# A change to a kernel

A Trainium2 kernel in raw Bass. Each change is traced through the code before it is run; then its result is given, and at the end why.

## The inputs

From the reference program:

~~~python
kernel_name = 'mk_seq_preln_d1_jaxref_r4_6d8ef3'
~~~

The reference program's inputs, by name, type and shape:

~~~text
L0_attn_x: float32 [8, 512, 512]
L0_attn_Wq: float32 [512, 512]
L0_attn_Wk: float32 [128, 512]
L0_attn_Wv: float32 [128, 512]
L0_attn_memory: float32 [128, 128]
L0_attn_memory_norm: float32 [128, 1]
L0_attn_memory_weight: float32 [1]
L0_ffn_router_w: float32 [16, 512]
L0_ffn_e_bias: float32 [16]
L0_ffn_gate_up_proj: float32 [16, 384, 512]
L0_ffn_down_proj: float32 [16, 512, 192]
L0_ffn_shared_gate_w: float32 [192, 512]
L0_ffn_shared_up_w: float32 [192, 512]
L0_ffn_shared_down_w: float32 [512, 192]
~~~

## The kernel

This version passes the check below. Parts that the changes do not touch are left out, as marked.

~~~python
from contextlib import ExitStack
import numpy as np
import concourse.bass as bass
from concourse import mybir
ALU = mybir.AluOpType
ACT = mybir.ActivationFunctionType
F32 = mybir.dt.float32
BF16 = mybir.dt.bfloat16
U32 = mybir.dt.uint32
I32 = mybir.dt.int32
AX_X = mybir.AxisListType.X
P = 128
D = 512
DC = D // P
SEQ = 512
NQ = 4
NH = 8
DH = 16
UT = 256
EPS = 1e-5
E = 16
K = 4
I = 192
# ... lines 24 to 26 left out
RW = 529
CW = D
# ... lines 29 to 34 stand in the diff
    return stride, E * stride
def attention(nc, T, io, shared, keep, scratch):
    x, wq, wk, wv, memory, memory_norm, memory_weight, router_w, e_bias = io
    NU = T // UT
    ctx = ExitStack()
    def sb(name, shape, dt=F32):
        return ctx.enter_context(nc.sbuf_tensor(name, shape, dt))
# ... lines 42 to 49 stand in the diff
    before = sb("before", [P, P], BF16)
    ones = sb("ones", [P, P], BF16)
    gate = sb("gate", [P, 4])
    half = sb("half", [P, 2])
    x_sb = sb("x_sb", [P, 2, 2, D])
    xn = sb("xn", [P, 2, D])
    xnT = sb("xnT", [P, DC, UT])
    stats = sb("stats", [P, 2, 6])
    mv = sb("mv", [P, 2, 2])
    rs = sb("rs", [P, 4, 2])
    qf = sb("qf", [P, NQ + 1, UT])
    rest = sb("rest", [P, NQ + 1, UT])
# ... lines 62 to 68 stand in the diff
    ks = sb("ks", [P, 4, SEQ], BF16)
    vs = sb("vs", [P, 4, 4, 32])
    prob = sb("prob", [P, 4, NQ, SEQ])
    mx = sb("mx", [P, 2, 16])
    mb = sb("mb", [P, 2, 2, 16], BF16)
    mT = sb("mT", [32, 2, P], BF16)
# ... lines 75 to 78 left out
    x2 = sb("x2", [P, 2, D])
# ... lines 80 to 83 left out
    mv2 = sb("mv2", [P, 2, 2])
    rs2 = sb("rs2", [P, 4, 2])
# ... lines 86 to 96 left out
    ps_max = ctx.enter_context(nc.psum_tensor("ps_max", [P, 2, 2, SEQ], F32))
    ps_exp = ctx.enter_context(nc.psum_tensor("ps_exp", [P, 2, SEQ], F32))
    ps_pv = ctx.enter_context(nc.psum_tensor("ps_pv", [P, SEQ], F32))
    ps_misc = ctx.enter_context(nc.psum_tensor("ps_misc", [P, SEQ], F32))
    misc_b = ps_misc[:, :].bitcast(BF16)
    identf, iota16, iotap, ebase, cnt, zero = (keep[k] for k in ("identf", "iota16", "iotap", "ebase", "cnt", "zero"))
    QK, XM, SUM, XN2, XS = (scratch[k] for k in ("QK", "XM", "SUM", "XN2", "XS"))
    X2 = SUM[0][0:T].rearrange("(u t p) d -> u t p d", t=2, p=P)
    s_w = sem("s_weights")
# ... lines 106 to 113 left out
    s_mv = sem("s_mean_var")
    s_rst = sem("s_rstd_steps")
    s_rstd = sem("s_rstd")
    s_xn = sem("s_xn")
    s_xnTp = sem("s_xnT_in_psum")
    s_xnT = sem("s_xnT")
    s_proj = sem("s_proj_in_psum")
    s_qf = sem("s_qkv_in_sbuf")
    s_v = sem("s_v")
    s_eq = sem("s_exp_q")
    s_eq1 = sem("s_exp_q_minus_1")
    s_sig = sem("s_sigma")
# ... lines 126 to 132 stand in the diff
    s_xmst = sem("s_xm_stored")
    s_stage = [sem(f"s_head_staged{k}") for k in range(4)]
# ... lines 135 to 139 left out
    s_mT = sem("s_maxT")
    s_mrow = [sem(f"s_max_rows{k}") for k in range(4)]
# ... lines 142 to 148 left out
    s_o = sem("s_o")
    s_misc = sem("s_misc_free")
# ... lines 151 to 157 left out
    s_mv2 = sem("s_mean_var2")
    s_rst2 = sem("s_rstd2_steps")
    s_rstd2 = sem("s_rstd2")
    s_xn2 = sem("s_xn2")
# ... lines 162 to 176 left out
    ROUTER = 13
    SLOTS = 6
# ... lines 179 to 188 stand in the diff
                with eng.Fori(0, repeats) as r:
# ... lines 190 to 208 stand in the diff
        return lo <= g < hi if isinstance(g, int) else True
    NG = 4 * NB
    block = ctx.enter_context(nc.Block())
    @block.sync
    def _(sp):
        def wait(s, n):
# ... lines 215 to 221 stand in the diff
            sp.dma_start(x_sb[:, bass.ds(a % 2, 1)], rows[:, bass.ds(a, 1), :, :]).then_inc(s_x, 16)
        def stage_head(b, k, g):
            if not (isinstance(g, int) and g < 4):
# ... lines 225 to 227 left out
            src = QK[bass.ds(b, 1), k]
            q = src[:, 0:NQ].rearrange("o q r t -> (o r) q t")
            kk = src[:, NQ].rearrange("o r t -> (o r) t")
            for to, n in ((0, 3), (3, 2), (5, 1)):
# ... lines 232 to 242 stand in the diff
                    wait(s_x2, 2 * c)
                wait(s_xmst, 16 * c + 16)
                sp.dma_start(xm_sb[:], XM[bass.ds(c, 1)].rearrange("o t p d -> (o p) t d")).then_inc(s_xml, 16)
            if a is not None:
                if not (isinstance(a, int) and a == 0):
                    store_xm(a - 1)
# ... lines 249 to 256 stand in the diff
            sp.dma_start(X2[bass.ds(c, 1)].rearrange("o t p d -> (o p) t d"), x2[:]).then_inc(s_x2st, 16)
        def store_xn2(c):
            wait(s_xn2, 2 * c + 2)
# ... lines 260 to 289 stand in the diff
        sp.dma_start(iotap[:], scratch["c_iotap"]).then_inc(s_const, 16)
        sp.dma_start(rest[:, 0, 0:P], scratch["c_before"]).then_inc(s_const, 16)
        sp.dma_start(gate[:, 0:1], memory_weight.partition_broadcast(P)).then_inc(s_const, 16)
# ... lines 293 to 306 stand in the diff
    def _(pool):
        def wait(s, n):
            pool.wait_ge(s, n)
            pool.sem_inc(s_plg, 1)
        def copy(out, in_):
            return pool.tensor_scalar(out, in_, 1.0, 0.0, ALU.mult, ALU.add)
# ... lines 313 to 325 left out
        def rstd(u, mv_, rs_, ready, steps, done):
# ... lines 327 to 331 left out
            wait(steps, 5 * u + 2)
            pool.tensor_tensor(rs_[:, 2, :], rs_[:, 0, :], rs_[:, 1, :], ALU.mult).then_inc(steps, 1)
            wait(steps, 5 * u + 3)
            pool.tensor_tensor(rs_[:, 2, :], rs_[:, 2, :], rs_[:, 1, :], ALU.mult).then_inc(steps, 1)
            wait(steps, 5 * u + 4)
# ... lines 337 to 359 stand in the diff
            if k == 0:
                wait(s_v, 2 * (b // 2) + 2)
            src = v_all[:, bass.ds((b // 2) * 4, 4), bass.ds((b % 2) * 4 * DH + k * DH, DH)]
            pool.tensor_copy(vs[:, k, :, 0:DH], src).then_inc(s_vs, 1)
        def scatter(c):
            wait(s_slot, c + 1)
            wait(s_xn2, 2 * c + 2)
            for t in range(2):
                for j in range(K):
# ... lines 369 to 432 stand in the diff
                               ACT.Copy).then_inc(s_xn2T, 1)
            def exp_logits():
# ... lines 435 to 445 stand in the diff
                    act.wait_ge(s_sc, n + 1)
                    if q == 0 and not (isinstance(g, int) and g < 3):
                        act.wait_ge(s_pv, 4 * g + s - 11)
                    act.activation(prob[:, s, q], ps_exp[:, q % 2], ACT.Exp, scale=SCALE).then_inc(s_exp, 1)
            def oT_out(g):
                act.wait_ge(s_pv, 4 * g - 8)
                if not (isinstance(g, int) and g == 3):
                    act.wait_ge(s_otp, g - 3)
                act.activation(oT[:], ps_pv[:], ACT.Copy).then_inc(s_oT, 1)
            def mT_out(g, k):
                act.wait_ge(s_mTp, g)
                if not (isinstance(g, int) and g < 3):
# ... lines 458 to 478 stand in the diff
        dve.memset(ks[ROWS:ROWS + 32, :, :], 1.0).then_inc(s_cst, 1)
        dve.memset(cnt[:], 0.0).then_inc(s_cst, 1)
        dve.wait_ge(s_gate, 1)
        dve.tensor_scalar(gate[:, 2:3], gate[:, 1:2], 1.0, None, ALU.add).then_inc(s_gate, 1)
# ... lines 483 to 489 left out
        dve.tensor_copy(identb[:], identf[:]).then_inc(s_cst, 1)
        dve.tensor_copy(before[:], rest[:, 0, 0:P]).then_inc(s_cst, 1)
        dve.tensor_scalar(tokf[:, 0:1], iotap[:], 1.0, None, ALU.mult)
        dve.tensor_scalar(tokf[:, 1:2], iotap[:], float(P), None, ALU.add).then_inc(s_tok, 1)
        dve.wait_ge(s_tok, 1)
# ... lines 495 to 543 stand in the diff
                if not (isinstance(c, int) and c == 0):
                    dve.wait_ge(s_x2st, 32 * c)
                for hf in range(2):
                    ring = (2 * (c // 2) + hf) % 8
# ... lines 548 to 554 stand in the diff
                stats_of(c, t, x2[:, t], stats2, mv2, s_bn2, s_mv2)
            def c_norm(t):
# ... lines 557 to 563 stand in the diff
            def router():
                if isinstance(c, int) and c == 0:
                    dve.wait_ge(s_eb, 48)
                dve.wait_ge(s_el, c + 1)
                link(dve.tensor_scalar(rt[:, 2], rt[:, 0], 1.0, None, ALU.add), 1)
                link(dve.reciprocal(rt[:, 1], rt[:, 2]), 2)
                link(dve.tensor_tensor(rt[:, 2], rt[:, 1], eb_sb[:, :].unsqueeze(1).to_broadcast([P, 2, E]), ALU.add), 3)
            def best():
# ... lines 572 to 575 left out
            def chosen():
# ... lines 577 to 589 left out
            def ranks_of():
# ... lines 591 to 594 left out
            def slots():
# ... lines 596 to 598 left out
                link2(dve.tensor_tensor(rk[:, 1], rk[:, 0], ebase[:, :].unsqueeze(1).to_broadcast([P, 2, E]), ALU.add), 4)
                link2(dve.tensor_tensor(mw[:], mk[:], rk[:, 1].unsqueeze(2).to_broadcast([P, 2, K, E]), ALU.mult), 5)
                link2(dve.tensor_reduce(slotf[:], mw[:], AX_X, ALU.add), 6)
                last = isinstance(c, int) and c == NU - 1
                if not (last or isinstance(c, int) and c == 0):
# ... lines 604 to 620 stand in the diff
                if not (isinstance(g, int) and g < 3):
                    dve.wait_ge(s_mTp, g - 2)
                dve.tensor_scalar(mb[:, j, 0], mx[:, j], -1.0, None, ALU.mult).then_inc(s_mh, 1)
                dve.wait_ge(s_mh, g)
                dve.scalar_tensor_tensor(mb[:, j, 1], mx[:, j], -1.0, mb[:, j, 0], ALU.mult, ALU.subtract).then_inc(s_mb, 1)
            def maxima(g, k, s, p):
                dve.wait_ge(s_maxp, 8 * g + 2 * s + p + 1)
                dve.tensor_reduce(mx[:, k % 2, 4 * s + 2 * p:4 * s + 2 * p + 2], ps_max[:, p], AX_X,
                                  ALU.max).then_inc(s_maxd, 1)
            def o_out(g, k):
                v = ps_misc[:, :].rearrange("p (n e) -> p n e", e=32)
                dve.wait_ge(s_otp, g - 2)
                dve.reciprocal(rec[:, :].unsqueeze(2), v[:, :, DH:DH + 1]).then_inc(s_rec, 1)
                dve.wait_ge(s_rec, g - 2)
                kk = (k + 1) % 4
# ... lines 636 to 714 stand in the diff
                set_free(s_xn2T, 2 * c + t + 1)
            def c_logits():
                if isinstance(c, int) and c == 0:
                    pe.wait_ge(s_eb, 48)
                free_misc()
                pe.wait_ge(s_xn2T, 2 * c + 2)
                for t in range(2):
                    for i in range(DC):
                        mm = pe.matmul(ps_misc[:, t * E:(t + 1) * E], xn2T[:, i, t * P:(t + 1) * P], rw_sb[:, i],
# ... lines 724 to 726 left out
            def c_rank():
                free_misc()
                pe.wait_ge(s_mkb, c + 1)
                for to, terms in enumerate((((before, 0),), ((before, 1), (ones, 0)), ((ones, 0), (ones, 1)))):
                    for n, (m, t) in enumerate(terms):
                        mm = pe.matmul(ps_misc[:, to * E:(to + 1) * E], m[:], mkb[:, t], start=(n == 0),
# ... lines 733 to 749 stand in the diff
                if s == 0 and p == 0:
                    pe.wait_ge(s_stage[k], STAGED * (b + 1))
                for i in range(2):
                    st = 2 * p + i
                    mm = pe.matmul(ps_max[:, p, i], qs[0:ROWS, k, s, st * P:(st + 1) * P], ks[0:ROWS, k], start=True,
# ... lines 755 to 767 left out
            def pv(g, kk, t, n):
                pe.wait_ge(s_exp, 4 * n + 4)
                if t == 0:
                    if not (isinstance(g, int) and g == 2):
                        pe.wait_ge(s_oT, g - 2)
                    pe.wait_ge(s_vs, g - 1)
                for q in range(NQ):
                    mm = pe.matmul(ps_pv[32 * q:32 * q + 32, :], vs[:, kk, t], prob[:, t, q], start=(t == 0), stop=(t == 3))
                mm.then_inc(s_pv, 1)
            def max_T(g, k):
                free_misc()
                pe.wait_ge(s_mb, g)
                pe.transpose(misc_b[0:32, 0:P], mb[:, (k + 1) % 2].rearrange("p a n -> p (a n)"), identb[:]).then_inc(s_mTp, 1)
                set_free(s_mT, g)
            def o_T(g):
                free_misc()
                pe.wait_ge(s_oT, g - 2)
                for i in range(4):
# ... lines 786 to 815 stand in the diff
    NT = T // P
# ... lines 817 to 827 left out
    def sb(name, shape, dt=F32):
        return ctx.enter_context(nc.sbuf_tensor(name, shape, dt))
    def sem(name):
        return ctx.enter_context(nc.semaphore(name))
    identf, iota16, iotap, ebase, cnt, zero = (keep[k] for k in ("identf", "iota16", "iotap", "ebase", "cnt", "zero"))
# ... lines 833 to 858 left out
    ps_x = ctx.enter_context(nc.psum_tensor("ps_x", [P, 2, DC, P], F32))
    ps_gu = ctx.enter_context(nc.psum_tensor("ps_gu", [P, 2, D], F32))
    ps_h = ctx.enter_context(nc.psum_tensor("ps_h", [P, DC, P], F32))
    ps_y = ctx.enter_context(nc.psum_tensor("ps_y", [P, 2, D], F32))
# ... lines 863 to 928 left out
        def wait(s, n):
            sp.wait_ge(s, n)
            sp.sem_inc(s_spg, 1)
# ... lines 932 to 971 left out
        first = [Pair(h, 0, h) for h in range(2)]
# ... lines 973 to 982 left out
        def wait(s, n):
            pool.wait_ge(s, n)
            pool.sem_inc(s_plg, 1)
# ... lines 986 to 1021 left out
        def body(before, pair, following, later):
            if before.exists and before.kind == ROUTED:
                add_rows(before)
# ... lines 1025 to 1074 left out
        def body(before, pair, following, later):
            silu(pair)
            if following.exists:
                x_out(following)
            if before.exists and not before.late:
                y_out(before)
            if before.exists and before.kind == SHARED and not before.late:
                store(before)
# ... lines 1083 to 1086 left out
        steps = [0]
# ... lines 1088 to 1253 left out
    NU = T // UT
# ... lines 1255 to 1284 left out
def kept(nc, ctx, T):
    def sb(name, shape, dt=F32):
        return ctx.enter_context(nc.sbuf_tensor(name, shape, dt))
    return {"identf": sb("identf", [P, P]), "iota16": sb("iota16", [P, E]), "iotap": sb("iotap", [P, 1]),
            "ebase": sb("ebase", [P, E]), "cnt": sb("cnt", [P, 1, E]), "zero": sb("zero", [P, RW]),
            "last_rows": sb("last_rows", [P, 2, RW]), "last_slots": sb("last_slots", [P, 2, K], U32),
            "sgu": sb("sgu_sb", [P, DC, 2 * I]), "sdn": sb("sdn_sb", [P, D]), "sdnr": sb("sdnr_sb", [P, D])}
def kernel(L0_attn_x, L0_attn_Wq, L0_attn_Wk, L0_attn_Wv, L0_attn_memory, L0_attn_memory_norm, L0_attn_memory_weight,
# ... lines 1293 to 1300 left out
    B, S, _ = x.shape
# ... lines 1302 to 1329 left out
~~~

## The check

Each version is built for the chip and then run in the instruction-level simulator with its race detector on. The run must end, and the outputs must be finite and agree with the reference within bounds. A version can fail by a data race, a semaphore race, a deadlock, NaN or inf, wrong values, a read of memory that it has not written, or a refusal by the build. The simulator fills memory that was never written with NaN and refuses most reads of bytes that still belong to an earlier tile.

## Change 1, to the kernel above

~~~diff
--- before.py
+++ after.py
@@ -29,6 +29,7 @@
 TOK = D + E
 ROWS = 6 * DH
 MROWS = 2
+MEM = 3
 SCALE = 1.0 / float(np.sqrt(np.float32(DH)))
 def sizes(T):
     stride = T + P
@@ -42,8 +43,7 @@
     def sem(name):
         return ctx.enter_context(nc.semaphore(name))
     w_sb = sb("w_sb", [P, DC, D + 2 * P])
-    mem_sb = sb("mem_sb", [P, P])
-    memn_sb = sb("memn_sb", [P, 1])
+    mem_sb = sb("mem_sb", [P, P + 1])
     rw_sb = sb("rw_sb", [P, DC, E])
     eb_sb = sb("eb_sb", [P, E])
     identb = sb("identb", [P, P], BF16)
@@ -62,7 +62,7 @@
     parts = sb("parts", [P, NQ + 1, PARTS, UT], BF16)
     sg = sb("sg", [P, NQ, UT])
     sig = sb("sig", [P, NQ, UT])
-    rn = sb("rn", [P, 2, 2, NQ])
+    rn = sb("rn", [P, 2, MEM])
     am = sb("am", [P, 2, D])
     v_all = sb("v_all", [P, T // P, P])
     qs = sb("qs", [P, 4, NQ, SEQ], BF16)
@@ -126,7 +126,7 @@
     s_split = sem("s_split_steps")
     s_parts = sem("s_parts")
     s_qk = sem("s_qk_stored")
-    s_den = sem("s_mem_norm_in_psum")
+    s_memw = sem("s_memory_weighted")
     s_rn = sem("s_mem_norm_steps")
     s_amp = sem("s_mem_in_psum")
     s_am = sem("s_mem_read")
@@ -179,10 +179,10 @@
     NB = NU
     PHASES = [(0, None, None, 2), (2, 0, None, 1), (3, 1, None, 2), (5, 3, 0, 1), (6, 4, 1, NU - 7), (NU - 1, NB - 3, NU - 6, 1),
               (None, NB - 2, NU - 5, 1), (None, NB - 1, NU - 4, 1), (None, NB, NU - 3, 1), (None, None, NU - 2, 2)]
-    def phases(eng, body, pair):
+    def phases(eng, body, first, last):
         for a0, b0, c0, repeats in PHASES:
             if b0 is None:
-                pair([[None if i is None else i + n for i in (a0, None, c0)] for n in range(2)])
+                first() if c0 is None else last()
             elif repeats == 1:
                 body(a0, b0, c0)
             else:
@@ -190,19 +190,28 @@
                     body(*(None if i is None else r + i for i in (a0, b0, c0)))
     def heads_of(b):
         return [(k, 4 * b + k) for k in range(4)]
-    MID, END = 0.0, 0.5
-    STAGGER = 6
-    def schedule(a, c, of_a, of_c):
+    PLACES = 32
+    APART_A, APART_C = 26, 10
+    MEM_ROUNDS = [[(0, 0), (0, 1), (0, 2)], [(0, 3), (1, 0), (1, 1)], [(1, 2), (1, 3)]]
+    def schedule(of_a, of_next, of_c):
         def at(place):
-            for of, unit in ((of_a, a), (of_c, c)):
-                for task in of.get(place, []) if unit is not None else []:
+            for table, p in ((of_a, place), (of_next, place - PLACES), (of_c, place)):
+                for task in table.get(p, []):
                     task()
         return at
-    def staggered(ats):
-        for e in range(16 + STAGGER):
-            for place in (MID, END):
-                for n, at in enumerate(ats):
-                    at(e - STAGGER * n + place)
+    def next_of(a):
+        return None if a is None or (isinstance(a, int) and a == NU - 1) else a + 1
+    def ends(tables, apart):
+        for p in range(-PLACES, PLACES + apart * (len(tables) - 1)):
+            for n, table in enumerate(tables):
+                for task in table.get(p - apart * n, []):
+                    task()
+    def early(table):
+        return {p: tasks for p, tasks in table.items() if p < 0}
+    def prologue(of_a):
+        ends([of_a(0), of_a(1), early(of_a(2))], APART_A)
+    def epilogue(of_c):
+        ends([of_c(NU - 2), of_c(NU - 1)], APART_C)
     def xn2_of(c):
         return keep["last_rows"] if isinstance(c, int) and c == NU - 1 else xn2
     def runs(g, lo, hi):
@@ -215,7 +224,7 @@
             sp.wait_ge(s, n)
             sp.sem_inc(s_spg, 1)
         def store_xm(a):
-            wait(s_am, 2 * a + 2)
+            wait(s_am, MEM * a + MEM)
             sp.dma_start(XM[bass.ds(a, 1)].rearrange("o t p d -> (o p) t d"), am[:]).then_inc(s_xmst, 16)
         def load_x(a):
             rows = x.rearrange("(u t p) d -> p u t d", p=P, t=2)
@@ -232,11 +241,6 @@
                 sp.dma_start(qs[to * DH:(to + n) * DH, k], q[0:n * DH]).then_inc(s_stage[k], 16)
             for to, part in enumerate((0, 0, 0, 1, 1, 2)):
                 sp.dma_start(ks[to * DH:(to + 1) * DH, k], kk[part * DH:(part + 1) * DH]).then_inc(s_stage[k], 16)
-        def max_rows(g, k):
-            wait(s_mT, g + 1)
-            for part in range(MROWS):
-                sp.dma_start(qs[ROWS + part:ROWS + part + 1, k].rearrange("p q (s j) -> p (q s) j", j=P),
-                             mT[16 * part:16 * part + 16, k % 2]).then_inc(s_mrow[k], 16)
         def loads(a, b, c):
             if c is not None:
                 if not (isinstance(c, int) and c == 0):
@@ -249,8 +253,9 @@
             elif isinstance(b, int) and b == NB - 2:
                 store_xm(NU - 1)
         def next_x(a):
-            if a is not None and not (isinstance(a, int) and a == NU - 1):
-                wait(s_mv, 2 * a + 2)
+            if next_of(a) is not None:
+                if not (isinstance(a, int) and a == 0):
+                    wait(s_am, MEM * a)
                 load_x(a + 1)
         def store_x2(c):
             wait(s_x2, 2 * c + 2)
@@ -260,30 +265,24 @@
             sp.dma_start(XN2[bass.ds(c, 1)].rearrange("o t p d -> (o p) t d"), xn2_of(c)[:, :, 0:D]).then_inc(s_x2st, 16)
         def body(a, b, c):
             for k, g in heads_of(b):
-                if k == 2:
-                    next_x(a)
-                if k == 1:
-                    loads(a, b, c)
                 if runs(g, 0, NG):
                     stage_head(b, k, g)
-                if runs(g, 2, NG + 2):
-                    max_rows(g - 2, (k + 2) % 4)
-            if c is not None:
+                if k == 0:
+                    loads(a, b, c)
+                if k == 1:
+                    next_x(a)
+                if k == 2 and c is not None:
+                    store_x2(c)
+                    store_xn2(c)
+        def first():
+            next_x(0)
+            next_x(1)
+            store_xm(0)
+        def last():
+            for c in (NU - 2, NU - 1):
+                loads(None, None, c)
                 store_x2(c)
                 store_xn2(c)
-        def pair(units):
-            (a0, _, c0), (a1, _, c1) = units
-            loads(a0, None, c0)
-            if a0 is not None:
-                next_x(a0)
-                loads(a1, None, None)
-                next_x(a1)
-            else:
-                store_x2(c0)
-                loads(None, None, c1)
-                store_xn2(c0)
-                store_x2(c1)
-                store_xn2(c1)
         load_x(0)
         sp.dma_start(identf[:], scratch["c_identf"]).then_inc(s_const, 16)
         sp.dma_start(iota16[:], scratch["c_iota16"]).then_inc(s_const, 16)
@@ -293,14 +292,14 @@
         sp.dma_start(w_sb[:, :, 0:D], wq).then_inc(s_w, 16)
         sp.dma_start(w_sb[:, :, D:D + P], wk).then_inc(s_w, 16)
         sp.dma_start(w_sb[:, :, D + P:], wv).then_inc(s_w, 16)
-        sp.dma_start(mem_sb[:], memory).then_inc(s_w, 16)
-        sp.dma_start(memn_sb[:], memory_norm).then_inc(s_w, 16)
+        sp.dma_start(mem_sb[:, 0:P], memory).then_inc(s_w, 16)
+        sp.dma_start(mem_sb[:, P:P + 1], memory_norm).then_inc(s_w, 16)
         sp.dma_start(rw_sb[:], router_w).then_inc(s_eb, 16)
         sp.dma_start(eb_sb[:], e_bias.partition_broadcast(P)).then_inc(s_eb, 16)
         sp.dma_start(ebase[:], scratch["c_ebase"]).then_inc(s_eb, 16)
         for k in ("sgu", "sdn", "sdnr"):
             sp.dma_start(keep[k][:], shared[k]).then_inc(s_ws, 16)
-        phases(sp, body, pair)
+        phases(sp, body, first, last)
         sp.wait_ge(s_ws, 48)
         sp.wait_ge(s_x2st, 32 * NU)
     @block.gpsimd
@@ -337,23 +336,27 @@
             pool.tensor_scalar(rs_[:, 2, :], rs_[:, 2, :], -0.5, 1.5, ALU.mult, ALU.add).then_inc(steps, 1)
             wait(steps, 5 * u + 5)
             pool.tensor_tensor(rs_[:, 3, :], rs_[:, 1, :], rs_[:, 2, :], ALU.mult).then_inc(done, 1)
-        def split(a):
-            wait(s_qf, 3 * a + 3)
-            if not (isinstance(a, int) and a == 0):
+        def split(a, chunk):
+            wait(s_qf, 3 * a + 2 + chunk)
+            if chunk == 0 and not (isinstance(a, int) and a == 0):
                 wait(s_qk, QK_DMAS * a)
-            copy(parts[:, :, 0], qf[:]).then_inc(s_split, 1)
-            wait(s_split, 3 * a + 1)
-            pool.tensor_tensor(rest[:], qf[:], parts[:, :, 0], ALU.subtract).then_inc(s_split, 1)
-            wait(s_split, 3 * a + 2)
-            copy(parts[:, :, 1], rest[:]).then_inc(s_split, 1)
-            wait(s_split, 3 * a + 3)
-            pool.tensor_tensor(parts[:, :, 2], rest[:], parts[:, :, 1], ALU.subtract).then_inc(s_parts, 1)
+            of = slice(2, NQ + 1) if chunk == 0 else slice(0, 2)
+            copy(parts[:, of, 0], qf[:, of]).then_inc(s_split, 1)
+            wait(s_split, 6 * a + 3 * chunk + 1)
+            pool.tensor_tensor(rest[:, of], qf[:, of], parts[:, of, 0], ALU.subtract).then_inc(s_split, 1)
+            wait(s_split, 6 * a + 3 * chunk + 2)
+            copy(parts[:, of, 1], rest[:, of]).then_inc(s_split, 1)
+            wait(s_split, 6 * a + 3 * chunk + 3)
+            pool.tensor_tensor(parts[:, of, 2], rest[:, of], parts[:, of, 1], ALU.subtract).then_inc(s_parts, 1)
         def store_split(a):
-            wait(s_parts, a + 1)
+            wait(s_parts, 2 * a + 2)
             for h in range(NH):
                 dst = QK[bass.ds(2 * (a // 2) + h // 4, 1), h % 4].rearrange("o q (s d) t -> (o d) (q s) t", d=DH)
                 pool.dma_start(dst[:, :, bass.ds((a % 2) * UT, UT)],
                                parts[h * DH:(h + 1) * DH].rearrange("p q s t -> p (q s) t")).then_inc(s_qk, 16)
+        def elu(a):
+            wait(s_eq, a + 1)
+            pool.tensor_scalar(sg[:], sg[:], 1.0, -1.0, ALU.min, ALU.add).then_inc(s_eq1, 1)
         def stage_v(b, k, g):
             if not (isinstance(g, int) and g < 4):
                 wait(s_pv, 4 * g - 12)
@@ -369,64 +372,62 @@
                     at = slot_now[:, t, j:j + 1]
                     pool.indirect_dma_start(XS, bass.IndirectOffsetOnAxis(ap=at, axis=0), xn2_of(c)[:, t],
                                              None).then_inc(s_sct, 16)
+        def of_a(a):
+            if a is None:
+                return {}
+            return {-10: [lambda: rstd(a, mv, rs, s_mv, s_rst, s_rstd)],
+                    10: [lambda: split(a, 0)], 16: [lambda: split(a, 1), lambda: elu(a), lambda: store_split(a)]}
+        def of_c(c):
+            if c is None:
+                return {}
+            of = {10: [lambda: rstd(c, mv2, rs2, s_mv2, s_rst2, s_rstd2)]}
+            if not (isinstance(c, int) and c == NU - 1):
+                of[31] = [lambda: scatter(c)]
+            return of
         def body(a, b, c):
-            def head_v(k):
-                if b is not None and runs(4 * b + k, 0, NG):
-                    stage_v(b, k, 4 * b + k)
-            head_v(0)
-            head_v(1)
-            if a is not None:
-                rstd(a, mv, rs, s_mv, s_rst, s_rstd)
-            if c is not None:
-                rstd(c, mv2, rs2, s_mv2, s_rst2, s_rstd2)
-            head_v(2)
-            if a is not None:
-                split(a)
-            head_v(3)
-            if a is not None:
-                store_split(a)
-            if c is not None:
-                scatter(c)
-        def pair(units):
-            (a0, _, c0), (a1, _, c1) = units
-            if a0 is not None:
-                for a in (a0, a1):
-                    rstd(a, mv, rs, s_mv, s_rst, s_rstd)
-                for a in (a0, a1):
-                    split(a)
-                    store_split(a)
-            else:
-                for c in (c0, c1):
-                    rstd(c, mv2, rs2, s_mv2, s_rst2, s_rstd2)
-                scatter(c0)
+            at = schedule(of_a(a), of_a(next_of(a)), of_c(c))
+            for k, g in heads_of(b):
+                for p in range(8):
+                    if p == 1 and runs(g, 0, NG):
+                        stage_v(b, k, g)
+                    at(8 * k + p)
         clear_sums()
-        phases(pool, body, pair)
+        phases(pool, body, lambda: prologue(of_a), lambda: epilogue(of_c))
         pool.wait_ge(s_sct, (NU - 1) * 2 * K * 16)
         pool.wait_ge(s_clear, 16 * 3)
     @block.scalar
     def _(act):
         act.wait_ge(s_const, 16 * 5)
         act.activation(gate[:, 1:2], gate[:, 0:1], ACT.Exp, scale=-1.0).then_inc(s_gate, 1)
-        def body(a, b, c):
+        def of_a(a):
+            if a is None:
+                return {}
             def xnT_out(t):
                 act.wait_ge(s_xnTp, 2 * a + t + 1)
                 act.activation(xnT[:, :, t * P:(t + 1) * P], ps_misc[:, :].rearrange("p (c t) -> p c t", c=DC),
                                ACT.Copy).then_inc(s_xnT, 1)
+            def v_out():
+                act.wait_ge(s_proj, 4 * a + 1)
+                act.activation(v_all[:, bass.ds(2 * a, 2)], ps_misc[:, 0:UT].rearrange("p (t f) -> p t f", t=2),
+                               ACT.Copy, scale=gate[:, 3:4]).then_inc(s_v, 1)
             def q_out(j):
-                act.wait_ge(s_proj, 3 * a + j + 1)
-                if j == 0 and not (isinstance(a, int) and a == 0):
-                    act.wait_ge(s_parts, a)
+                act.wait_ge(s_proj, 4 * a + (4, 2)[j])
+                if j == 1 and not (isinstance(a, int) and a == 0):
+                    act.wait_ge(s_parts, 2 * a)
                     act.wait_ge(s_sig, a)
                 act.activation(qf[:, 2 * j:2 * j + 2], ps_misc[:, :].rearrange("p (q t) -> p q t", q=2),
                                ACT.Copy).then_inc(s_qf, 1)
-            def kv_out():
-                act.wait_ge(s_proj, 3 * a + 3)
-                act.activation(v_all[:, bass.ds(2 * a, 2)], ps_misc[:, UT:].rearrange("p (t f) -> p t f", t=2),
-                               ACT.Copy).then_inc(s_v, 1)
+            def k_out():
+                act.wait_ge(s_proj, 4 * a + 3)
                 act.activation(qf[:, NQ], ps_misc[:, 0:UT], ACT.Copy).then_inc(s_qf, 1)
             def exp_q():
                 act.wait_ge(s_qf, 3 * a + 3)
                 act.activation(sg[:], qf[:, 0:NQ], ACT.Exp).then_inc(s_eq, 1)
+            return {-4: [lambda: xnT_out(0)], -2: [lambda: xnT_out(1)], 1: [v_out], 7: [lambda: q_out(1)], 9: [k_out],
+                    15: [lambda: q_out(0)], 16: [exp_q]}
+        def of_c(c):
+            if c is None:
+                return {}
             def xn2T_out(t):
                 act.wait_ge(s_xn2Tp, 2 * c + t + 1)
                 act.activation(xn2T[:, :, t * P:(t + 1) * P], ps_misc[:, :].rearrange("p (c t) -> p c t", c=DC),
@@ -435,11 +436,9 @@
                 act.wait_ge(s_lg, c + 1)
                 act.activation(rt[:, 0], ps_misc[:, 0:2 * E].rearrange("p (t e) -> p t e", t=2), ACT.Exp,
                                scale=-1.0).then_inc(s_el, 1)
-            at = schedule(a, c, {5: [lambda: xnT_out(0)], 6: [lambda: xnT_out(1)], 7 + END: [lambda: q_out(0)],
-                                 8 + END: [lambda: q_out(1)], 9: [kv_out, exp_q]},
-                          {7 + END: [lambda: xn2T_out(0)], 8 + END: [lambda: xn2T_out(1)], 10: [exp_logits]}
-                          if a is None else
-                          {10: [lambda: xn2T_out(0)], 11: [lambda: xn2T_out(1)], 11 + END: [exp_logits]})
+            return {16: [lambda: xn2T_out(0)], 20: [lambda: xn2T_out(1)], 25: [exp_logits]}
+        def body(a, b, c):
+            at = schedule(of_a(a), of_a(next_of(a)), of_c(c))
             def exps(g, s, qs_):
                 for q in qs_:
                     n = 16 * g + 4 * s + q - 32
@@ -458,21 +457,25 @@
                     times = (g - 3) // 4 + 1 if isinstance(g, int) else b + (k == 3)
                     act.wait_ge(s_mrow[(k + 1) % 4], 16 * MROWS * times)
                 act.activation(mT[:, (k + 1) % 2], misc_b[0:32, 0:P], ACT.Copy).then_inc(s_mT, 1)
-            if b is None:
-                return at
+            def max_rows(g, k):
+                act.wait_ge(s_mT, g)
+                for part in range(MROWS):
+                    act.dma_start(qs[ROWS + part:ROWS + part + 1, (k + 3) % 4].rearrange("p q (s j) -> p (q s) j", j=P),
+                                  mT[16 * part:16 * part + 16, (k + 1) % 2]).then_inc(s_mrow[(k + 3) % 4], 16)
             for k, g in heads_of(b):
                 for s in range(4):
-                    if runs(g, 2, NG + 2):
-                        exps(g, s, (0, 1))
-                    at(4 * k + s + MID)
-                    if runs(g, 2, NG + 2):
-                        exps(g, s, (2, 3))
-                    at(4 * k + s + END)
-                    if s == 0 and runs(g, 3, NG + 3):
-                        oT_out(g)
-                    if s == 1 and runs(g, 1, NG + 1):
-                        mT_out(g, k)
-        phases(act, body, lambda units: staggered([body(*unit) for unit in units]))
+                    for half_ in range(2):
+                        p = 2 * s + half_
+                        if runs(g, 2, NG + 2):
+                            exps(g, s, (2 * half_, 2 * half_ + 1))
+                        if p == 0 and runs(g, 3, NG + 3):
+                            oT_out(g)
+                        if p == 4 and runs(g, 1, NG + 1):
+                            max_rows(g, k)
+                        at(8 * k + p)
+                        if p == 3 and runs(g, 1, NG + 1):
+                            mT_out(g, k)
+        phases(act, body, lambda: prologue(of_a), lambda: epilogue(of_c))
     @block.vector
     def _(dve):
         dve.memset(ones[:], 1.0).then_inc(s_cst, 1)
@@ -495,49 +498,51 @@
         dve.wait_ge(s_zero, 1)
         dve.tensor_scalar(zero[:, TOK:TOK + 1].bitcast(U32), iotap[:], float(T), None, ALU.add)
         dve.sem_inc(s_misc, 1)
+        dve.wait_ge(s_w, 16 * 5)
+        dve.tensor_scalar(mem_sb[:, 0:P], mem_sb[:, 0:P], gate[:, 1:2], None, ALU.mult).then_inc(s_memw, 1)
         def gated(s, n):
             dve.wait_ge(s, n)
             dve.sem_inc(s_dvg, 1)
-        def body(a, b, c):
-            def stats_of(u, t, src, st, mv_, bn, done):
-                dve.bn_stats(st[:, t], src).then_inc(bn, 1)
-                gated(bn, 2 * u + t + 1)
-                dve.bn_aggr(mv_[:, t], st[:, t]).then_inc(done, 1)
-            def normalise(u, t, src, out, mv_, rs_, ready, done):
-                dve.wait_ge(ready, u + 1)
-                dve.tensor_scalar(out[:, t, 0:D], src, mv_[:, t, 0:1], rs_[:, 3, t:t + 1], ALU.subtract,
-                                  ALU.mult).then_inc(done, 1)
+        def stats_of(u, t, src, st, mv_, bn, done):
+            dve.bn_stats(st[:, t], src).then_inc(bn, 1)
+            gated(bn, 2 * u + t + 1)
+            dve.bn_aggr(mv_[:, t], st[:, t]).then_inc(done, 1)
+        def of_a(a):
+            if a is None:
+                return {}
             def x_of(t):
                 return x_sb[:, bass.ds(a % 2, 1), t].rearrange("p o d -> p (o d)")
             def a_stats(t):
                 gated(s_x, 16 * a + 16)
                 stats_of(a, t, x_of(t), stats, mv, s_bn, s_mv)
             def a_norm(t):
+                dve.wait_ge(s_rstd, a + 1)
                 if not (isinstance(a, int) and a == 0):
                     dve.wait_ge(s_xnTp, 2 * a)
-                normalise(a, t, x_of(t), xn, mv, rs, s_rstd, s_xn)
-            def a_elu(step):
-                if step == 0:
-                    dve.wait_ge(s_eq, a + 1)
-                    dve.tensor_scalar(sg[:], sg[:], 1.0, -1.0, ALU.min, ALU.add).then_inc(s_eq1, 1)
-                else:
-                    dve.wait_ge(s_eq1, a + 1)
-                    dve.tensor_tensor(sig[:], qf[:, 0:NQ], sg[:], ALU.max).then_inc(s_sig, 1)
-            def mem_norm():
-                dve.wait_ge(s_den, a + 1)
-                dve.reciprocal(rn[:, 0], ps_misc[:, 0:2 * NQ].rearrange("p (t q) -> p t q", t=2)).then_inc(s_rn, 1)
-                dve.wait_ge(s_rn, 2 * a + 1)
-                dve.tensor_scalar(rn[:, 1], rn[:, 0], gate[:, 1:2], None, ALU.mult).then_inc(s_rn, 1)
-            def mem_out(t):
-                dve.wait_ge(s_rn, 2 * a + 2)
-                dve.wait_ge(s_amp, 2 * a + t + 1)
-                if t == 0 and not (isinstance(a, int) and a == 0):
+                dve.tensor_scalar(xn[:, t], x_of(t), mv[:, t, 0:1], rs[:, 3, t:t + 1], ALU.subtract, ALU.mult).then_inc(s_xn, 1)
+            def elu():
+                dve.wait_ge(s_eq1, a + 1)
+                if not (isinstance(a, int) and a == 0):
+                    dve.wait_ge(s_amp, MEM * a)
+                dve.tensor_tensor(sig[:], qf[:, 0:NQ], sg[:], ALU.max).then_inc(s_sig, 1)
+            def mem_out(n):
+                pieces = MEM_ROUNDS[n]
+                dve.wait_ge(s_amp, MEM * a + n + 1)
+                sums_ = ps_misc[:, 0:len(pieces) * (P + 1)].rearrange("p (i f) -> p i f", f=P + 1)
+                dve.reciprocal(rn[:, n % 2, 0:len(pieces)].unsqueeze(2), sums_[:, :, P:P + 1]).then_inc(s_rn, 1)
+                dve.wait_ge(s_rn, MEM * a + n + 1)
+                if n == 0 and not (isinstance(a, int) and a == 0):
                     dve.wait_ge(s_xmst, 16 * a)
-                for q in range(NQ):
+                for i, (t, q) in enumerate(pieces):
                     f = slice(q * P, (q + 1) * P)
-                    last = dve.scalar_tensor_tensor(am[:, t, f], ps_misc[:, f], rn[:, 1, t, q:q + 1], x_of(t)[:, f],
+                    last = dve.scalar_tensor_tensor(am[:, t, f], sums_[:, i, 0:P], rn[:, n % 2, i:i + 1], x_of(t)[:, f],
                                                     ALU.mult, ALU.add)
                 last.then_inc(s_am, 1)
+            return {-16: [lambda: a_stats(0)], -14: [lambda: a_stats(1)], -7: [lambda: a_norm(0)], -6: [lambda: a_norm(1)], 20: [elu], 21: [lambda: mem_out(0)], 23: [lambda: mem_out(1)],
+                    31: [lambda: mem_out(2)]}
+        def of_c(c):
+            if c is None:
+                return {}
             def c_residual(t):
                 dve.wait_ge(s_xml, 16 * c + 16)
                 dve.wait_ge(s_o, 8 * (c // 2) + 8)
@@ -548,7 +553,7 @@
                     o = o_all[:, bass.ds(ring, 1), bass.ds((2 * (c % 2) + t) * NQ, NQ)].rearrange("p r q h d -> p (r q) (h d)")
                     x4 = x2[:, t].rearrange("p (q v f) -> p q v f", q=NQ, v=2)[:, :, hf]
                     m4 = xm_sb[:, t].rearrange("p (q v f) -> p q v f", q=NQ, v=2)[:, :, hf]
-                    last = dve.scalar_tensor_tensor(x4, o, gate[:, 3:4], m4, ALU.mult, ALU.add)
+                    last = dve.tensor_tensor(x4, o, m4, ALU.add)
                 last.then_inc(s_x2, 1)
             def c_stats(t):
                 gated(s_x2, 2 * c + t + 1)
@@ -557,7 +562,9 @@
                 if not (isinstance(c, int) and c in (0, NU - 1)):
                     dve.wait_ge(s_sct, 2 * K * 16 * c)
                     dve.wait_ge(s_xn2Tp, 2 * c)
-                normalise(c, t, x2[:, t], xn2_of(c), mv2, rs2, s_rstd2, s_xn2)
+                dve.wait_ge(s_rstd2, c + 1)
+                dve.tensor_scalar(xn2_of(c)[:, t, 0:D], x2[:, t], mv2[:, t, 0:1], rs2[:, 3, t:t + 1], ALU.subtract,
+                                  ALU.mult).then_inc(s_xn2, 1)
             def link(ins, n):
                 ins.then_inc(s_rt, 1)
                 gated(s_rt, ROUTER * c + n)
@@ -604,17 +611,11 @@
                     dve.wait_ge(s_sct, 2 * K * 16 * c)
                 dve.tensor_scalar(xn2_of(c)[:, :, TOK:TOK + 1].bitcast(U32), tokf[:, :].unsqueeze(2), -float(UT), None, ALU.add)
                 dve.tensor_copy((keep["last_slots"] if last else slot_now)[:], slotf[:]).then_inc(s_slot, 1)
-            at = schedule(a, c, {0: [lambda: a_stats(0)], 1: [lambda: a_stats(1)], 4: [lambda: a_norm(0)],
-                                 4 + END: [lambda: a_norm(1)], 9 + END: [lambda: a_elu(0)], 10: [lambda: a_elu(1)],
-                                 12: [mem_norm], 12 + END: [lambda: mem_out(0)], 15 + END: [lambda: mem_out(1)]},
-                          {1: [lambda: c_residual(0)], 1 + END: [lambda: c_residual(1)], 3: [lambda: c_stats(0)],
-                           3 + END: [lambda: c_stats(1)], 5: [lambda: c_norm(0)], 5 + END: [lambda: c_norm(1)],
-                           10 + END: [router], 11: [best], 11 + END: [chosen], 12 + END: [ranks_of], 13: [weights],
-                           13 + END: [slots]}
-                          if a is None else
-                          {7: [lambda: c_residual(0)], 7 + END: [lambda: c_residual(1)], 8: [lambda: c_stats(0)],
-                           8 + END: [lambda: c_stats(1)], 9: [lambda: c_norm(0), lambda: c_norm(1)],
-                           11 + END: [router], 12: [best], 12 + END: [chosen], 13: [ranks_of], 13 + END: [weights], 14 + END: [slots]})
+            return {6: [lambda: c_residual(0)], 7: [lambda: c_residual(1)], 8: [lambda: c_stats(0)], 9: [lambda: c_stats(1)],
+                    13: [lambda: c_norm(0)], 14: [lambda: c_norm(1)], 26: [router], 27: [best], 28: [chosen],
+                    29: [ranks_of], 30: [weights], 31: [slots]}
+        def body(a, b, c):
+            at = schedule(of_a(a), of_a(next_of(a)), of_c(c))
             def split_max(g, k):
                 dve.wait_ge(s_maxd, 8 * g)
                 j = (k + 1) % 2
@@ -636,79 +637,84 @@
                 bb = b if k == 3 else b - 1
                 dve.tensor_tensor(o_all[:, bass.ds(bb % 8, 1), :, kk].rearrange("p r n d -> p (r n) d"), v[:, :, 0:DH],
                                   rec[:, :].unsqueeze(2).to_broadcast([P, 16, DH]), ALU.mult).then_inc(s_o, 1)
-            if b is None:
-                return at
             for k, g in heads_of(b):
                 for s in range(4):
-                    if s == 0 and runs(g, 1, NG + 1):
-                        split_max(g, k)
-                    if runs(g, 0, NG):
-                        maxima(g, k, s, 0)
-                    at(4 * k + s + MID)
-                    if runs(g, 0, NG):
-                        maxima(g, k, s, 1)
-                    if s == 2 and runs(g, 3, NG + 3):
-                        o_out(g, k)
-                    at(4 * k + s + END)
-        phases(dve, body, lambda units: staggered([body(*unit) for unit in units]))
+                    for half_ in range(2):
+                        p = 2 * s + half_
+                        if p == 0 and runs(g, 1, NG + 1):
+                            split_max(g, k)
+                        if runs(g, 0, NG):
+                            maxima(g, k, s, half_)
+                        if p == 2 and runs(g, 3, NG + 3):
+                            o_out(g, k)
+                        at(8 * k + p)
+        phases(dve, body, lambda: prologue(of_a), lambda: epilogue(of_c))
     @block.tensor
     def _(pe):
         pe.wait_ge(s_const, 16 * 5)
         pe.wait_ge(s_cst, 5)
         last_use = []
-        def body(a, b, c):
-            def free_misc():
-                for s, n in last_use:
-                    pe.wait_ge(s, n)
-            def set_free(s, n):
-                last_use[:] = [(s, n)]
-            def transposes(src, t, ready, n, done):
-                pe.wait_ge(ready, n)
-                for i in range(DC):
-                    mm = pe.transpose(ps_misc[:, i * P:(i + 1) * P], src[:, t, i * P:(i + 1) * P], identf[:])
-                mm.then_inc(done, 1)
+        def free_misc():
+            for s, n in last_use:
+                pe.wait_ge(s, n)
+        def set_free(s, n):
+            last_use[:] = [(s, n)]
+        def transposes(src, t, ready, n, done):
+            pe.wait_ge(ready, n)
+            for i in range(DC):
+                mm = pe.transpose(ps_misc[:, i * P:(i + 1) * P], src[:, t, i * P:(i + 1) * P], identf[:])
+            mm.then_inc(done, 1)
+        def of_a(a):
+            if a is None:
+                return {}
             def a_T(t):
                 free_misc()
                 transposes(xn, t, s_xn, 2 * a + t + 1, s_xnTp)
                 set_free(s_xnT, 2 * a + t + 1)
-            def a_q(j):
-                if isinstance(a, int) and a == 0 and j == 0:
+            def a_v():
+                free_misc()
+                if isinstance(a, int) and a == 0:
                     pe.wait_ge(s_w, 16 * 5)
-                free_misc()
                 pe.wait_ge(s_xnT, 2 * a + 2)
-                for q in range(2):
+                for t in range(2):
+                    for i in range(DC):
+                        mm = pe.matmul(ps_misc[:, t * P:(t + 1) * P], xnT[:, i, t * P:(t + 1) * P],
+                                       w_sb[:, i, D + P:D + 2 * P], start=(i == 0), stop=(i == DC - 1))
+                mm.then_inc(s_proj, 1)
+                set_free(s_v, a + 1)
+            def a_q(j, part):
+                steps = [(q, i) for q in range(2) for i in range(DC)]
+                if part == 0:
+                    free_misc()
+                for q, i in steps[(0, 3, 6)[part]:(3, 6, 8)[part]]:
                     o = (2 * j + q) * P
-                    for i in range(DC):
-                        mm = pe.matmul(ps_misc[:, q * UT:(q + 1) * UT], w_sb[:, i, o:o + P], xnT[:, i], start=(i == 0),
-                                       stop=(i == DC - 1))
-                mm.then_inc(s_proj, 1)
-                set_free(s_qf, 3 * a + j + 1)
-            def a_kv():
+                    mm = pe.matmul(ps_misc[:, q * UT:(q + 1) * UT], w_sb[:, i, o:o + P], xnT[:, i], start=(i == 0),
+                                   stop=(i == DC - 1))
+                if part == 2:
+                    mm.then_inc(s_proj, 1)
+                    set_free(s_qf, 3 * a + (3, 1)[j])
+            def a_k():
                 free_misc()
                 for i in range(DC):
-                    pe.matmul(ps_misc[:, 0:UT], w_sb[:, i, D:D + P], xnT[:, i], start=(i == 0), stop=(i == DC - 1))
-                for t in range(2):
-                    for i in range(DC):
-                        mm = pe.matmul(ps_misc[:, UT + t * P:UT + (t + 1) * P], xnT[:, i, t * P:(t + 1) * P],
-                                       w_sb[:, i, D + P:D + 2 * P], start=(i == 0), stop=(i == DC - 1))
+                    mm = pe.matmul(ps_misc[:, 0:UT], w_sb[:, i, D:D + P], xnT[:, i], start=(i == 0), stop=(i == DC - 1))
                 mm.then_inc(s_proj, 1)
-                set_free(s_qf, 3 * a + 3)
-            def a_den():
+                set_free(s_qf, 3 * a + 2)
+            def a_mem(n):
                 free_misc()
+                if isinstance(a, int) and a == 0 and n == 0:
+                    pe.wait_ge(s_memw, 1)
                 pe.wait_ge(s_sig, a + 1)
-                for t in range(2):
-                    for q in range(NQ):
-                        mm = pe.matmul(ps_misc[:, t * NQ + q:t * NQ + q + 1], sig[:, q, t * P:(t + 1) * P], memn_sb[:],
-                                       start=True, stop=True)
-                mm.then_inc(s_den, 1)
-                set_free(s_rn, 2 * a + 1)
-            def a_mem(t):
-                free_misc()
-                for q in range(NQ):
-                    mm = pe.matmul(ps_misc[:, q * P:(q + 1) * P], sig[:, q, t * P:(t + 1) * P], mem_sb[:], start=True,
-                                   stop=True)
+                for i, (t, q) in enumerate(MEM_ROUNDS[n]):
+                    mm = pe.matmul(ps_misc[:, i * (P + 1):(i + 1) * (P + 1)], sig[:, q, t * P:(t + 1) * P], mem_sb[:],
+                                   start=True, stop=True)
                 mm.then_inc(s_amp, 1)
-                set_free(s_am, 2 * a + t + 1)
+                set_free(s_am, MEM * a + n + 1)
+            return {-4: [lambda: a_T(0)], -2: [lambda: a_T(1)], 1: [a_v], 5: [lambda: a_q(1, 0)], 6: [lambda: a_q(1, 1)],
+                    7: [lambda: a_q(1, 2)], 9: [a_k], 13: [lambda: a_q(0, 0)], 14: [lambda: a_q(0, 1)], 15: [lambda: a_q(0, 2)],
+                    21: [lambda: a_mem(0)], 23: [lambda: a_mem(1)], 31: [lambda: a_mem(2)]}
+        def of_c(c):
+            if c is None:
+                return {}
             def c_T(t):
                 free_misc()
                 transposes(xn2_of(c), t, s_xn2, 2 * c + t + 1, s_xn2Tp)
@@ -733,17 +739,11 @@
                                        stop=(n == len(terms) - 1))
                 mm.then_inc(s_rkp, 1)
                 set_free(s_misc, c + 2)
-            if b is None and (a == 1 or c == NU - 1):
-                pass
-            elif a is not None:
-                last_use[:] = [] if isinstance(a, int) and a == 0 else [(s_am, 2 * a)]
-            else:
-                last_use[:] = [(s_am, 2 * NU), (s_misc, c + 1)] + ([(s_o, 4 * b - 3)] if b is not None else [])
-            at = schedule(a, c, {5: [lambda: a_T(0)], 6: [lambda: a_T(1)], 7 + END: [lambda: a_q(0)], 8 + END: [lambda: a_q(1)],
-                                 9: [a_kv], 12: [a_den], 12 + END: [lambda: a_mem(0)], 15 + END: [lambda: a_mem(1)]},
-                          {7 + END: [lambda: c_T(0)], 8 + END: [lambda: c_T(1)], 10: [c_logits], 12 + END: [c_rank]}
-                          if a is None else
-                          {10: [lambda: c_T(0)], 11: [lambda: c_T(1)], 11 + END: [c_logits], 13: [c_rank]})
+            return {16: [lambda: c_T(0)], 20: [lambda: c_T(1)], 25: [c_logits], 29: [c_rank]}
+        def body(a, b, c):
+            last_use[:] = ([(s_xnT, 2 * a + 2)] if a is not None else [(s_am, MEM * NU)]) + (
+                [(s_am, MEM * a)] if a is not None else []) + ([(s_misc, c + 1)] if c is not None else [])
+            at = schedule(of_a(a), of_a(next_of(a)), of_c(c))
             def scores_for_max(g, k, s, p):
                 if not (isinstance(g, int) and 8 * g + 2 * s + p < 2):
                     pe.wait_ge(s_maxd, 8 * g + 2 * s + p - 1)
@@ -786,30 +786,31 @@
                     mm = pe.transpose(ps_misc[:, i * P:(i + 1) * P], oT[:, i * P:(i + 1) * P], identf[:])
                 mm.then_inc(s_otp, 1)
                 set_free(s_o, g - 2)
-            if b is None:
-                return at
             for k, g in heads_of(b):
                 for s in range(4):
                     for half_ in range(2):
+                        p = 2 * s + half_
                         if runs(g, 2, NG + 2):
                             scores(g, k, s, (2 * half_,))
                         if runs(g, 0, NG):
                             scores_for_max(g, k, s, half_)
                         if runs(g, 2, NG + 2):
                             scores(g, k, s, (2 * half_ + 1,))
-                        if half_ == 0:
-                            at(4 * k + s + MID)
-                            if s == 0:
-                                if runs(g, 3, NG + 3):
-                                    pv(g - 1, (k + 1) % 4, 3, 4 * g - 9)
-                            elif runs(g, 2, NG + 2):
-                                pv(g, (k + 2) % 4, s - 1, 4 * g - 8 + s - 1)
-                    at(4 * k + s + END)
-                    if s == 1 and runs(g, 1, NG + 1):
-                        max_T(g, k)
-                    if s == 2 and runs(g, 3, NG + 3):
-                        o_T(g)
-        phases(pe, body, lambda units: staggered([body(*unit) for unit in units]))
+                        if p == 0 and runs(g, 3, NG + 3):
+                            for t in (2, 3):
+                                pv(g - 1, (k + 1) % 4, t, 4 * g - 12 + t)
+                        if p == 4 and runs(g, 2, NG + 2):
+                            for t in (0, 1):
+                                pv(g, (k + 2) % 4, t, 4 * g - 8 + t)
+                        at(8 * k + p)
+                        if p == 2 and runs(g, 3, NG + 3):
+                            o_T(g)
+                        if p == 3 and runs(g, 1, NG + 1):
+                            max_T(g, k)
+        def last():
+            last_use[:] = [(s_misc, NU - 1)]
+            epilogue(of_c)
+        phases(pe, body, lambda: prologue(of_a), last)
     ctx.close()
 def feed_forward(nc, T, io, keep, scratch, out):
     wts_w, dnr_w = io
~~~

### Trace

1. Hunks in order.
- Constant `MEM = 3`; `memn_sb` is folded into `mem_sb [P, P+1]`; `rn` becomes `[P, 2, 3]`; `s_den` becomes `s_memw`.
- `phases` takes `first`/`last`; `schedule` gains a table for the next unit; `ends`, `prologue`, `epilogue` are new.
- SP: `store_xm` counts in threes, `max_rows` leaves SP, `next_x` changes its wait, `body`/`first`/`last` are reordered.
- Pool: `split` runs in two chunks, `s_parts` is 2 per unit, and `elu` moves here.
- ACT: V, q1, K, q0 order; `s_proj` is 4 per unit; V is scaled by `gate[:, 3:4]`; `max_rows` is issued here.
- DVE: `mem_sb` is scaled in place; three memory rounds; the residual is a plain add.
- PE: `ps_misc` users are reordered and `last_use` is reset per body.

2. Operands of the memory rounds. A round has at most 3 pieces of 129 fp32 columns, 387 of the 512 in the bank, each a single start/stop group. `mem_sb[:, 0:P]` and `[:, P:P + 1]` are loaded with `s_w`; DVE waits for 80, scales the first 128 columns and increments `s_memw`; PE waits for it at a = 0, n = 0. Column 128 stays unscaled, so it is the old denominator. Dividing by it gives the old product with `gate[:, 1:2]`. These operands are legal.

3. V scaling. `v_out` writes gate3 times V. The ones column of `vs` is not scaled, so `rec` is unchanged and o carries gate3. The residual drops the same factor. The lines that write `gate[:, 3:4]` are left out; their order before DVE's first `s_xn` cannot be fully read, but the old code consumed the value on DVE.

4. Projection counts for a = 0, 1, last: `s_proj` 4a+1 V, 4a+2 q1, 4a+3 K, 4a+4 q0. ACT waits match. `s_qf` reaches 3a+1, 3a+2, 3a+3 in that order. `split` chunk 0 waits for 3a+2 and reads columns 2..4 (q1 and K); chunk 1 waits for 3a+3 and reads 0..1. Steps are 6a+1..3 and 6a+4..6, six increments per unit. Reuse of `qf` is held by `s_parts >= 2a` and `s_sig >= a`. `sg` is rewritten by `exp_q` behind the same wait, and `sig` is held by `s_amp >= 3a`. All close.

5. `ps_misc` order in the prologue. With a spacing of 26, unit 0 has memory rounds at 21, 23, 31. Unit 1 has transposes at 22, 24, V at 27, q1 parts at 31, 32, 33. At 31 unit 0 comes first, so its round 2 precedes `a_q(1, 0)`, which waits `s_am >= 3`. Unit 1's rounds fall at 47, 49, 57, and unit 2's early transposes at 48, 50. No other user falls between split q parts. In the bodies, q parts sit at 5..7 and 13..15, while `o_T` follows place 8k+2 and `max_T` 8k+3: 2, 3, 10, 11, 18, 19, 26, 27. No interleave.

6. `last_use` reset. The last user of a body with a is `a_mem(2)` at 31, giving `s_am` 3a at the next body. `c_rank(c-1)` gave `s_misc` c+1, which is also listed. In the epilogue `s_misc >= NU-1` is the value of rank NU-3. These match.

7. `max_rows` on ACT. `mT_out(g, k)` runs at p = 3 and increments `s_mT` to g. At p = 4 `max_rows` waits for `s_mT >= g`, so two DMAs of head g-1 go out with their own `s_mrow`. `mT_out` writes slot (k+1)%2 and `max_rows` reads the same slot. For k = 1 the target is head 0 in both terms, (k+3)%4. Consistent.

8. `x_sb` slots in the loop. `next_x(a)` waits `s_am >= 3a`, so unit a-1 has finished with slot (a+1)%2. Is load a complete when load a+1 goes out on the same `s_x`? On DVE `a_stats` of unit a sits at -16, that is place 16 of body a-1, and passes `gated(s_x, 16 * a + 16)` before the memory round at 31 that raises `s_am` to 3a. So load a had all its increments. For a = 1 in the prologue the same holds: stats of unit 1 at p = 10, `s_am` 3 at p = 31.

9. The same question for a = 0. The new code is `if not (isinstance(a, int) and a == 0): wait(s_am, MEM * a)`, then `load_x(a + 1)`. For a = 0 there is no wait. The removed line was `wait(s_mv, 2 * a + 2)`, which held load 1 until both statistics of unit 0 were taken, hence until `s_x` had reached 16 by load 0 alone. SP now issues `load_x(0)`, constant and weight DMAs, then `first()`, whose first act is `next_x(0)`, `load_x(1)`. Is there a wait on SP between them? The printed lines from `load_x(0)` through `for k in ("sgu", "sdn", "sdnr")` to `phases(sp, body, first, last)` are `dma_start` calls only.

10. Both loads increment `s_x` by 16. DVE's first `gated(s_x, 16)` wants load 0. The Trainium skill's DMA page says that completion is not FIFO per issuing engine, and that two DMAs in flight sharing a semaphore can satisfy a wait before the first has landed, since the later one's engine completions fill the count. Load 1 may supply, say, 3 of the 16 while three engines of load 0 are unfinished. The slots differ (0 and 1), so the buffers do not collide; the fault is that the wait at 16 can be met by either DMA's increments, and the reads of `x_sb` slot 0 behind it lose their order.

11. Does anything else order load 0 before load 1? DVE's waits on `s_const`/`s_w` concern other semaphores, and SP waits for none of them. Nothing else orders the two.

12. Remaining sharing. `store_xm(0)` follows `s_am >= 3`, and `mem_out(0)` of unit 1 waits `s_xmst >= 16`. Store 1 can go out only after unit 1's rounds. `s_w`, `s_const`, `s_eb` are waited for at totals. No cyclic wait appears: `load_x(2)` needs `s_am` 3, reached at p = 31, before unit 2's statistics at p = 36.

13. Forecast: the counts, columns and bank order hold, but the unguarded second x load leaves two DMAs in flight on `s_x` with a wait for the first one's value. That ambiguity exists on every schedule and is met at the first statistics. A data race on `x_sb` is the same fault in another form; the semaphore race is ranked first.

Verdict before the run: it fails with a semaphore race (chance of passing: 10 in 100).

### Result

The version passed the check. It also gave the right result on a Trainium2 chip.

## Why change 1 passed

A near version deadlocked:

~~~text
DeadlockException: Deadlock detected!
simulate(): machine quiescent with 42 timeline(s) still parked — deadlock:
  core 0 I-2045: parked on SemWait { wait: SyncWait { sync_type: semaphore, id: 115, ant_name: Some("s_proj_in_psum"), wait_mode: sem_ge_imm, wait_value: Some(8), wait_reg: None }, receive_overhead_ns: 8 }
  core 0 I-3986: parked on SemWait { wait: SyncWait { sync_type: semaphore, id: 107, ant_name: Some("s_x_loaded"), wait_mode: sem_ge_imm, wait_value: Some(48), wait_reg: None }, receive_overhead_ns: 11 }
[cut]
~~~

From that version to this one:

~~~diff
--- before.py
+++ after.py
@@ -192,5 +192,5 @@
         return [(k, 4 * b + k) for k in range(4)]
     PLACES = 32
-    APART_A, APART_C = 20, 10
+    APART_A, APART_C = 26, 10
     MEM_ROUNDS = [[(0, 0), (0, 1), (0, 2)], [(0, 3), (1, 0), (1, 1)], [(1, 2), (1, 3)]]
     def schedule(of_a, of_next, of_c):
~~~

The deciding place is the prologue's place order on DVE. SP sends `load_x(2)` only after `wait(s_am, MEM * a)` with a = 1, that is `s_am >= 3`. The third increment comes from unit 0's `mem_out(2)`, at place 31.

DVE runs unit 2's `a_stats(0)`, which needs `s_x >= 48`, at place 2 * APART_A - 16. With `APART_A, APART_C = 26, 10` that is 36, after 31, so the load can be released first.

With 20 it is 24. DVE then parks on `s_x_loaded` 48 before it reaches place 31, and SP waits for the `s_am` value that only DVE can give. The message shows the `s_x_loaded` wait. Its other wait, `s_proj_in_psum` 8, fits ACT's `q_out(0)` of unit 1 (4 + 4). PE's `a_q(0, 0)` of that unit, at place 33, first calls `free_misc()`, which holds `(s_am, 3)` set by `a_mem(2)`. The message names no engines, so this assignment is likely but follows the values.

The deciding rule comes from the code: an in-order engine must reach the increment that frees a load before it waits for that load. In the bodies the next unit's statistics sit at place 16, while the needed `s_am` value was completed in the preceding body or prologue.

The trace in hindsight. The forecast was wrong. Step 11 dismissed DVE's `s_w` wait because it concerns another semaphore. Before any statistics DVE executes `dve.wait_ge(s_w, 16 * 5)`, and those five loads are issued by SP after `load_x(0)`. The DMA page says a semaphore increment lands only after every earlier write from that SDMA engine. A full weight load over 16 engines therefore implies that load 0's data landed on them. That closes the feared early read; the use of all 16 is likely from the 128-partition destinations, since the source shapes are not all printed.

Steps 10 and 13 thus overstated the fault, and "on every schedule" had no support: the page describes a possible early fill, which this earlier wait removes. The simulator pass alone would not settle the chip, but the chip run was also correct.

Step 12 did reach the place that matters, with 31 before 36, and closed it correctly, though in one line and without noting that the spacing of 26 decides it.

To carry over. When DMAs share a semaphore, check whether the consumer already waited for a later DMA that the same engine issued and that uses the same SDMA engines before calling it a race. When prologue units are staggered, compute the place of each load's wait and of the increment that releases the load, on the same engine.
